# A change to a kernel

A Trainium2 kernel in raw Bass. Each change is traced through the code before it is run; then its result is given, and at the end why.

## The inputs

From the reference program:

~~~python
kernel_name = 'mk_macaron_d1_jaxref_r4_9d4e77'
~~~

The reference program's inputs, by name, type and shape:

~~~text
L0_attn_x: float32 [8, 512, 256]
L0_attn_weight: float32 [4096, 256]
L0_ffn_wqkv: float32 [2, 256, 1536]
L0_ffn_q_scale: float32 [2, 64]
L0_ffn_k_scale: float32 [2, 64]
L0_ffn_wo: float32 [2, 512, 256]
L0_ffn_ln_g: float32 [2, 256]
L0_ffn_ln_b: float32 [2, 256]
L0_ffn_w1: float32 [2, 256, 1364]
L0_ffn_b1: float32 [2, 1364]
L0_ffn_w2: float32 [2, 682, 256]
L0_ffn_b2: float32 [2, 256]
~~~

## The kernel

This version passes the check below. Parts that the changes do not touch are left out, as marked.

~~~python
from contextlib import ExitStack
import numpy as np
import concourse.bass as bass
from concourse import mybir
ALU = mybir.AluOpType
ACT = mybir.ActivationFunctionType
AX = mybir.AxisListType
F32 = mybir.dt.float32
F32R = mybir.dt.float32r
P = 128
B, N, D = 8, 512, 256
NT = N // P
KD = D // P
HEADS, DH = 8, 64
PAIRS = HEADS // 2
INNER = HEADS * DH
HID = int(D * 4 * 2 / 3)
FJ = HID // P
HR = HID - FJ * P
QK_SCALE = 8.0
EPS = 1e-5
LAYERS = 2
ROUNDS = LAYERS * B
GH = 16
GS = D // GH
GSCALE = float(GS) ** -0.5
MASKED = -1e37
PHASE1 = ("s0 g0 v0 a0 q1 u0 b1 k1 s1 g1 d1 Q0 a1 c0 v1 u1 q2 w0 g2 K0 b2 x0 l0 k2 a2 d2 u2 s2 w1 "
          "v2 g3 a3 c1 Q1 u3 q3 b3 w2 j0 K1 k3 g4 s3 Q2 a4 d3 u4 v3 c2 w3 c3 g5 K2 Q3 a5 K3 n0").split()
SLOTS = 12
AV_OUT = (5, 7, 9, 11)
PREP = 9
LATE = {-1: ["u5", "w4"], 0: ["w5"], 4: ["e0"], 7: ["y0"]}
W_SLOT = 10
W_SWITCH = 9
EARLY = {11: ["q0", "b0", "k0", "d0"]}
# ... lines 37 to 51 left out
def build_macaron(nc, x, g_w, wqkv, q_scale, k_scale, wo, ln_g, ln_b, w1, b1, w2, b2, tables, out):
    with ExitStack() as ctx, nc.allow_non_contiguous_dma(reason="vectors by feature"):
        build(nc, ctx, x, g_w, wqkv, q_scale, k_scale, wo, ln_g, ln_b, w1, b1, w2, b2, tables, out)
def build(nc, ctx, x, g_w, wqkv, q_scale, k_scale, wo, ln_g, ln_b, w1, b1, w2, b2, tables, out):
    def sb(name, shape, dt=F32, c=ctx):
        return c.enter_context(nc.sbuf_tensor(name, shape, dt))
    def sem(name):
        return ctx.enter_context(nc.semaphore(name))
    def need(eng, s, value):
        if isinstance(value, int) and value <= 0:
            return
        eng.wait_ge(s, value)
    def need_apart(eng, *waits):
        for s, v in waits:
            need(eng, s, v)
            eng.sem_inc(S["apart"], 1)
    def f32(ap):
        return ap.bitcast(F32)
    stream = nc.dram_tensor("stream", (2 * ROUNDS, N, D), F32, kind="Internal").ap()
    x_mid = nc.dram_tensor("x_mid", (2, B, N, D), F32, kind="Internal").ap()
    def tokens(ap, row):
        if isinstance(row, int):
            return ap[row].rearrange("(t p) d -> p t d", p=P)
        return ap[bass.ds(row, 1)].rearrange("o (t p) d -> p (o t) d", p=P)
# ... lines 76 to 82 left out
    wqkv_s = [sb(f"wqkv_{s}", [P, KD, 3 * INNER], F32R) for s in ("hi", "lo")]
    wo_s = [sb(f"wo_{s}", [P, PAIRS, D], F32R) for s in ("hi", "lo")]
    w1_s = [sb(f"w1_{s}", [P, KD, 2 * HID], F32R) for s in ("hi", "lo")]
    w2_s = [sb(f"w2_{s}", [P, FJ + 1, D], F32R) for s in ("hi", "lo")]
    probs = sb("probs", [P, 3, NT, 2 * P])
    flat = probs[:].rearrange("p a b c -> p a (b c)")
# ... lines 89 to 116 left out
    ssq = sb("ssq", [P, NT, 2 * HEADS], c=ffn_mem)
    rinv = sb("rinv", [P, NT, 2 * HEADS], c=ffn_mem)
    rq = sb("rq", [P, 2, NT, HEADS], c=ffn_mem)
    mx = sb("mx", [P, HEADS, NT], c=ffn_mem)
    nb = sb("nb", [P, HEADS, NT], c=ffn_mem)
    zs = sb("zs", [P, HEADS, NT], c=ffn_mem)
    rz = sb("rz", [P, HEADS, NT], c=ffn_mem)
    st = sb("st", [P, NT, 2, 6], c=ffn_mem)
    mv = sb("mv", [P, NT, 2], c=ffn_mem)
    ve = sb("ve", [P, NT], c=ffn_mem)
    rs = sb("rs", [P, NT], c=ffn_mem)
    ffn_mem.close()
    glb_mem = ExitStack()
    gw = [sb(f"gw_{s}", [P, GH * KD, D], F32R, glb_mem) for s in ("hi", "lo")]
    gx = [sb(f"gx{r}", [P, NT, D], c=glb_mem) for r in range(2)]
    flat_w1, flat_w2 = [[w_[:].rearrange("p k d -> p (k d)") for w_ in ws] for ws in (w1_s, w2_s)]
    gy0 = [sb(f"gy_{s}", [P, NT, D], F32R, glb_mem)[:] for s in ("hi", "lo")]
    gy = [gy0, [w_[:, 0:NT * D].rearrange("p (t d) -> p t d", d=D) for w_ in flat_w2]]
    goT = [[w_[:, r * KD * N:(r + 1) * KD * N].rearrange("p (c n) -> p c n", n=N) for w_ in flat_w1]
           for r in range(2)]
    ga = raw[:, 0:2 * NT * GH * GS].rearrange("p (s t h c g) -> p s t h c g", s=2, t=NT, h=GH // 4, c=4)
    gaT = [[w_[:, 2 * KD * N:2 * KD * N + N] for w_ in flat_w1], [w_[:, NT * D:NT * D + N] for w_ in flat_w2]]
    ge = sb("ge", [P, 4, N], c=glb_mem)
    ges = [sb(f"ge_{s}", [P, 4, N], F32R, glb_mem) for s in ("hi", "lo")]
    gz = sb("gz", [P, GH, NT], c=glb_mem)
    grz = sb("grz", [P, GH, NT], c=glb_mem)
    gst = sb("gst", [P, NT, 6], c=glb_mem)
    gmv = sb("gmv", [P, NT, 2], c=glb_mem)
    gve = sb("gve", [P, NT], c=glb_mem)
    grs = sb("grs", [P, NT], c=glb_mem)
    gn_wide = sb("gn", [P, 3 * INNER], c=glb_mem)
    gn = gn_wide[:, 0:NT * D].rearrange("p (t d) -> p t d", d=D)
    gout = sb("gout", [P, NT, D], c=glb_mem)
    glb_mem.close()
    psum = ctx.enter_context(nc.psum_tensor("psum", [P, 8, N], F32))
    RB = [psum[:, 0, :], psum[:, 1, :]]
    TB = [psum[:, 2, :], psum[:, 3, :]]
    AV = psum[:, 4, :]
    UB = psum[:, 5, :]
    PAIR = [AV, UB]
    ACC = [psum[:, 6, :], psum[:, 7, :]]
    names = """apart consts zeros x0_out x0_stats x0_var x0_rs x0_z stage
        w_in0 w_in1 w_hi w_lo w_small rope_ok bias_mm bias_ok
        x_in x_stored shift_in xold_in
        pe_z pe_qkv pe_qk_t pe_s pe_p pe_av pe_wo pe_n pe_w1 pe_w2
        act_x act_z act_sq act_v act_qk act_exp act_p act_av act_n act_gate act_u
        dve_z dve_rope dve_sum dve_ssq dve_v dve_rq dve_y dve_k dve_s dve_nb dve_rz dve_p dve_av dve_wo
        dve_st dve_mv dve_var dve_n dve_nlo dve_hid dve_w2
        pool_r pool_q pool_k pool_n pool_rs pool_u
        g_in g_sum g_out g_st g_mv g_var g_rs g_y g_yhi g_ylo g_pack g_t g_tc g_s g_exp g_hi g_lo g_o g_ohi g_olo
        g_rz g_w g_acc g_st2 g_mv2 g_var2 g_rs2 g_z""".split() + [f"x0_in{b}" for b in range(B)]
    S = {n: sem(n) for n in names}
    def stage_end(eng, k):
        eng.drain().then_inc(S["stage"], 1)
        eng.wait_ge(S["stage"], 5 * (k + 1))
    block = ctx.enter_context(nc.Block())
    NORM = "ljny"
    def rounds_before(n, m):
        return n if n is not None else (m // ROUNDS + 1) * ROUNDS
    F_STEPS = PHASE1 + sum(LATE.values(), [])
    def before(step, kinds):
        earlier = [x_ for x_ in PHASE1[:PHASE1.index(step)] if x_[0] in kinds]
        return earlier[-1] if earlier else None
    def rounds(eng, call, prep, early, a_round, start, w_a, last_f):
        n0 = call * ROUNDS
# ... lines 182 to 186 left out
        def one(n, odd, at, norm=True, feed=True, ahead=True, **kw):
            a_round(n, n - 2 if feed else None, n - 1 if norm else None, odd, ahead=ahead,
                    f_final=at >= B + 2, g_final=plain if at >= B + 1 else 0, nxt="loop0" if at < B else "loop1", **kw)
        one(n0, 0, 0, norm=False, feed=False, load=2 * call)
# ... lines 191 to 206 left out
    W_A, W_F = 3, 3
    G_CHUNKS = 8
    G_COLS = GH * KD // G_CHUNKS
    gate_hid_flat = gate_hid[:].rearrange("p a n -> p (a n)")
    def w_buf(k):
        if k % 2 == 0:
            return wbuf[:]
        if k == w_base(0) + 1:
            return raw[:, 0:3 * INNER]
        return gn_wide[:] if k == w_base(2) + 1 else gate_hid_flat[:, 0:3 * INNER]
    def g_buf(c):
        return (wbuf, raw[:, 2 * NT * GH * GS:])[c % 2][:, 0:G_COLS * D]
    def w_base(stage):
        return stage * (W_A + W_F) + (G_CHUNKS if stage >= 2 else 0)
    G_BASE = 2 * (W_A + W_F)
    CHUNK_DMAS = [1, 1, 1, 1, 1, 3] * 2 + [1] * G_CHUNKS + [1, 1, 1, 1, 1, 3] * 2
    def chunk_in(eng, k):
        eng.wait_ge(S[f"w_in{k % 2}"], 16 * sum(CHUNK_DMAS[k % 2:k + 1:2]))
    def weights_done(eng, k):
        eng.wait_ge(S["w_lo"], k)
    G_STEPS = GH * NT
    def sequences(eng, body):
        body(0, 0, "first")
        with eng.Fori(0, B // 2 - 1) as pair:
            body(2 * pair + 1, 1, "middle")
            body(2 * pair + 2, 0, "middle")
        body(B - 1, 1, "last")
    def steps(which, tail):
        return range(G_STEPS + (tail if which == "last" else 0))
    def back(b, r, which, k, lag):
        if k >= lag:
            return (b, r, k - lag) if k - lag < G_STEPS else (None, None, None)
        return (None, None, None) if which == "first" else (b - 1, 1 - r, k - lag + G_STEPS)
    LAG_O = 2
    LAG_W = LAG_O + NT
    LAG_OUT = 5 - (NT - 1)
    LAG_ADD = 11 - (NT - 1)
    LAG_END = LAG_ADD + 1
    TAIL = LAG_END + 4
    NEXT_ST, NEXT_VAR, NEXT_POW, NEXT_N, NEXT_HI, NEXT_LO = 24, 26, 26, 28, 30, 32
    W_G, W_NEXT = 3, 40
    END_ST, END_VAR, END_POW, END_N = LAG_END, LAG_END + 1, LAG_END + 1, LAG_END + 3
    @block.sync
    def _(sp):
        for b in range(B):
            sp.dma_start(x_all[:, b * NT:(b + 1) * NT, :], tokens(x, b)).then_inc(S[f"x0_in{b}"], 16)
        def chunk(k, dst_src):
            if k >= 2:
                sp.wait_ge(S["w_lo"], k - 1)
            for dst, src in dst_src:
                sp.dma_start(dst, src).then_inc(S[f"w_in{k % 2}"], 16)
        def w_qkv(stage):
            l, k = stage % LAYERS, w_base(stage)
            if stage:
                sp.wait_ge(S["dve_rope"], 2 * NT * B * stage)
                sp.wait_ge(S["dve_w2"], 2 * (B * stage - 2))
            sp.dma_start(rope[:], tables).then_inc(S["w_small"], 16)
            for i, ap in enumerate((q_scale, k_scale)):
                sp.dma_start(qks[:, i, :], ap[l:l + 1, :].to_broadcast([P, DH])).then_inc(S["w_small"], 16)
            for kt in range(KD):
                chunk(k + kt, [(w_buf(k + kt), wqkv[l, kt * P:(kt + 1) * P, :])])
        def w_o(stage):
            l, k = stage % LAYERS, w_base(stage)
            chunk(k + 2, [(w_buf(k + 2)[:, 0:PAIRS * D].rearrange("p (k d) -> p k d", d=D),
                           wo[l].rearrange("(k p) d -> p k d", p=P))])
        def w_a(stage):
            w_qkv(stage)
            w_o(stage)
        def w_f(stage):
            l, k = stage % LAYERS, w_base(stage) + W_A
            need(sp, S["dve_w2"], 2 * B * stage)
            sp.dma_start(lnp[:, 0, :], ln_g[l].rearrange("(k p) -> p k", p=P)).then_inc(S["w_small"], 16)
# ... lines 279 to 292 left out
        def start(stage):
            pass
# ... lines 295 to 301 left out
        def prep(n, stored):
            waits = [(S["pe_z"], KD * n), (S["act_x"], n)]
            if stored is not None:
                waits.append((S["x_stored"], stored))
            need_apart(sp, *waits)
            sp.dma_start(xnext[:], tokens(stream, n)).then_inc(S["x_in"], 16)
        def shift(m, xmid):
            sp.wait_ge(S["dve_wo"], 2 * m + 2)
            need(sp, S["pe_n"], KD * m)
            need(sp, S["dve_y"], m)
            sp.dma_start(nrm[1:P, :, P:D], xmid[0:P - 1, :, P:D]).then_inc(S["shift_in"], 16)
            sp.dma_start(nrm[0:1, 1:NT, P:D], xmid[P - 1:P, 0:NT - 1, P:D]).then_inc(S["shift_in"], 16)
        def x_old(m, call):
            need_apart(sp, (S["pe_n"], KD * (m + 1)))
            before_ = x if call == 0 else x_mid[1]
            sp.dma_start(nrm[:], tokens(before_, m - call * ROUNDS - B)).then_inc(S["xold_in"], 16)
        def keep(m, xmid, final, call):
            need_apart(sp, (S["dve_w2"], 2 * m + 2))
            if final:
                after = x_mid[0] if call == 0 else out
                sp.dma_start(tokens(after, m - call * ROUNDS - B), xmid[:]).then_inc(S["x_stored"], 16)
            else:
                sp.dma_start(tokens(stream, m + B), xmid[:]).then_inc(S["x_stored"], 16)
        for call in range(2):
            def a_round(n, f, g, odd, f_final, g_final, nxt, ahead, load=None, switch=None, fresh=None, call=call):
                if g is not None:
                    shift(g, xmids[1 - odd])
                if nxt:
                    prep(n + 1, 16 * (n - 2) if nxt == "loop0" else 16 * (n - 6))
                if g is not None and g_final:
                    x_old(g, call)
                if f is not None:
                    keep(f, xmids[odd], f_final, call)
                if load is not None:
                    w_f(load)
            def last_f(m, call=call):
                shift(m, xmids[1])
                x_old(m, call)
                keep(m - 1, xmids[0], True, call)
                keep(m, xmids[1], True, call)
                sp.wait_ge(S["x_stored"], 16 * (m + 1))
                stage_end(sp, 1 + 2 * call)
            rounds(sp, call, prep, lambda n, todo: None, a_round, start, w_a, last_f)
            if call == 0:
                sp.sem_inc(S["g_out"], 1)
                for b in range(2):
                    sp.dma_start(gx[b][:], tokens(x_mid[0], b)).then_inc(S["g_in"], 16)
                for c in range(G_CHUNKS):
                    chunk(G_BASE + c, [(g_buf(c).rearrange("p (k d) -> p k d", d=D),
                                        g_w[c * G_COLS * P:(c + 1) * G_COLS * P, :].rearrange("(k p) d -> p k d", p=P))])
                def store(b, r):
                    need_apart(sp, (S["g_acc"], NT * GH * (b + 1)))
                    sp.dma_start(tokens(x_mid[1], b), gx[r][:]).then_inc(S["g_sum"], 16)
                    need_apart(sp, (S["g_z"], b + 1))
                    sp.dma_start(tokens(stream, b + ROUNDS), gout[:]).then_inc(S["g_out"], 16)
                def sequence(b, r, which):
                    if which != "first":
                        store(b - 1, 1 - r)
                        if which != "last":
                            need_apart(sp, (S["g_sum"], 16 * b))
                            sp.dma_start(gx[1 - r][:], tokens(x_mid[0], b + 1)).then_inc(S["g_in"], 16)
                        else:
                            w_a(2)
                sequences(sp, sequence)
                store(B - 1, 1)
                sp.wait_ge(S["g_sum"], 16 * B)
                sp.wait_ge(S["g_out"], 16 * B + 1)
                stage_end(sp, 2)
    @block.gpsimd
    def _(pool):
        nc.gpsimd.memset(ident[:], 0.0)
        nc.gpsimd.memset(mask[:], 0.0)
        nc.gpsimd.memset(half0[:], -0.5)
        nc.gpsimd.memset(minus_half[:], -0.5).then_inc(S["consts"], 1)
        pool.wait_ge(S["consts"], 1)
        nc.gpsimd.affine_select(out=ident[:], in_=ident[:], compare_op=ALU.not_equal, fill=1.0, base=0,
# ... lines 378 to 383 left out
        for half in range(2):
            cols = slice(half * B * NT // 2, (half + 1) * B * NT // 2)
            pool.wait_ge(S["x0_var"], half + 1)
            nc.gpsimd.tensor_tensor(rs0[:, cols], ve0[:, cols], half0[:, cols], ALU.pow).then_inc(S["x0_rs"], 1)
        stage_end(pool, 0)
        def prep(n, stored):
            pass
        def start(stage):
            nc.gpsimd.memset(f32(v_s[0][:, :, :, DH:2 * DH]), 0.0)
            nc.gpsimd.memset(f32(v_s[1][:, :, :, DH:2 * DH]), 0.0).then_inc(S["zeros"], 1)
        def w_a(stage):
            pass
        def phase1(n, f, g, todo=PHASE1):
            for step in todo:
                kind, i = step[0], int(step[1])
                m = g if kind in NORM else f
                if kind == "b" and n is not None:
                    r = i % 2
                    pool.wait_ge(S["dve_rope"], 2 * (NT * n + i) + 1)
                    nc.gpsimd.tensor_tensor(m1[0][r], m1[0][r], m2[0], ALU.add).then_inc(S["pool_q"], 1)
                if kind == "d" and n is not None:
                    r = i % 2
                    pool.wait_ge(S["dve_rope"], 2 * (NT * n + i) + 2)
                    nc.gpsimd.tensor_tensor(m1[1][r], m1[1][r], m2[1], ALU.add).then_inc(S["pool_k"], 1)
                if kind == "s" and n is not None:
                    pool.wait_ge(S["dve_ssq"], NT * n + i + 1)
                    need(pool, S["act_exp"], HEADS * n)
                    nc.gpsimd.tensor_tensor(rinv[:, i, :], ssq[:, i, :], minus_half[:], ALU.pow
                                            ).then_inc(S["pool_r"], 1)
                if m is None:
                    continue
                if kind == "l":
                    pool.wait_ge(S["dve_var"], m + 1)
                    nc.gpsimd.tensor_tensor(rs[:], ve[:], minus_half[:, 0:NT], ALU.pow).then_inc(S["pool_rs"], 1)
                if kind == "u":
                    hr, s = (gate[:, i % 2, :], P) if i < FJ else (hid_r[0:HR + 1], HR + 1)
                    pool.wait_ge(S["act_u"], (FJ + 1) * m + i + 1)
                    nc.gpsimd.tensor_tensor(pT[1][0:s, i % 2, 0:N], hr, f32(pT[0][0:s, i % 2, 0:N]), ALU.subtract
                                            ).then_inc(S["pool_u"], 1)
        def early(n, todo):
            phase1(n, None, None, todo)
        def a_round(n, f, g, odd, f_final, g_final, nxt, ahead, load=None, switch=None, fresh=None):
            phase1(n, f, g)
            for s in range(-1, SLOTS):
# ... lines 428 to 435 left out
                for i in range(NT):
                    a = P if i == 0 else 0
                    last = nc.gpsimd.tensor_scalar(probs[:, h % 3, i, a:], probs[:, h % 3, i, a:], rz[:, h, i:i + 1],
                                                   1.0, ALU.mult, ALU.mult)
                last.then_inc(S["pool_n"], 1)
        for call in range(2):
            def last_f(m, call=call):
                phase1(None, m - 1, m, F_STEPS)
                phase1(None, m, None, F_STEPS)
                stage_end(pool, 1 + 2 * call)
            rounds(pool, call, prep, early, a_round, start, w_a, last_f)
            if call == 0:
                def power(s_in, s_out, b):
                    pool.wait_ge(S[s_in], b + 1)
                    nc.gpsimd.tensor_tensor(grs[:], gve[:], minus_half[:, 0:NT], ALU.pow).then_inc(S[s_out], 1)
                def sequence(b, r, which):
                    for k in steps(which, TAIL):
                        if k < G_STEPS:
                            pool.wait_ge(S["g_hi"], G_STEPS * b + k + 1)
                            if which != "first" or k >= 4:
                                pool.wait_ge(S["g_o"], KD * (G_STEPS * b + k - 3))
                            nc.gpsimd.tensor_tensor(ges[1][:, k % 4, :], ge[:, k % 4, :], f32(ges[0][:, k % 4, :]),
                                                    ALU.subtract).then_inc(S["g_lo"], 1)
                        if k == NEXT_POW and which != "last":
                            power("g_var", "g_rs", b + 1)
                        c, _, kk = back(b, r, which, k, END_POW)
                        if kk == G_STEPS - 1:
                            power("g_var2", "g_rs2", c)
                power("g_var", "g_rs", 0)
                sequences(pool, sequence)
                stage_end(pool, 2)
    @block.scalar
    def _(act):
        copy = nc.scalar.copy
        def split_hi(k, outs):
            chunk_in(act, k)
            for o, i, scale in outs:
                if scale is None:
                    last = copy(o, i)
                else:
                    last = nc.scalar.activation(o, i, ACT.Copy, scale=scale)
            last.then_inc(S["w_hi"], 1)
        def w_qkv(stage):
            k = w_base(stage)
            need(act, S["pe_qkv"], 12 * B * stage)
            for kt in range(KD):
                split_hi(k + kt, [(wqkv_s[0][:, kt, :], w_buf(k + kt), None)])
        def w_o(stage):
            k = w_base(stage)
            need(act, S["pe_wo"], PAIRS * B * stage)
            split_hi(k + 2, [(wo_s[0][:].rearrange("p k d -> p (k d)"), w_buf(k + 2)[:, 0:PAIRS * D], None)])
            weights_done(act, k + W_A)
        w_a = w_o
        def w_f(stage):
            k = w_base(stage) + W_A
            need(act, S["dve_w2"], 2 * B * stage)
            act.wait_ge(S["w_small"], 16 * (9 * stage + 9))
            for kt in range(KD):
                split_hi(k + kt, [(w1_s[0][:, kt, :], w_buf(k + kt)[:, 0:2 * HID], lnp[:, 0, kt:kt + 1])])
            v = w_buf(k + 2).rearrange("p (k d) -> p k d", d=D)
            split_hi(k + 2, [(w2_s[0][:, 0:FJ, :], v[:, 0:FJ, :], None),
                             (w2_s[0][0:HR + 1, FJ, :], v[0:HR + 1, FJ, :], None)])
            weights_done(act, k + W_F)
        def start(stage):
            weights_done(act, w_base(stage) + W_A)
        w_qkv(0)
        w_o(0)
        stage_end(act, 0)
        def prep(n, stored):
            need(act, S["pe_qkv"], 12 * n)
            for half in range(KD):
                act.wait_ge(S["pe_z"], KD * n + half + 1)
                if half == 0:
                    copy(hT[0][:, 0, :], RB[0]).then_inc(S["act_z"], 1)
                else:
                    copy(hT[0][:, 1, 1:N], RB[1][:, 0:N - 1]).then_inc(S["act_z"], 1)
        def phase1(n, f, g, todo=PHASE1):
            for step in todo:
                kind, i = step[0], int(step[1])
                m = g if kind in NORM else f
                if n is not None:
                    if kind == "x":
                        act.wait_ge(S["x_in"], 16 * (n + 1))
                        need(act, S["dve_wo"], 2 * n)
                        copy(xin[:], xnext[:]).then_inc(S["act_x"], 1)
                    if kind in "qk":
                        w = "qk".index(kind)
# ... lines 523 to 525 left out
                        else:
                            act.wait_ge(S["dve_sum"], 2 * (NT * n + i) - 1 + w)
                        nc.scalar.activation(sq[w], RB[(3 * i + w) % 2], ACT.Square).then_inc(S["act_sq"], 1)
                    if kind == "v":
                        act.wait_ge(S["pe_qkv"], 12 * n + 3 * i + 3)
                        need(act, S["pe_av"], HEADS * n)
                        copy(v_s[0][:, i].rearrange("p a (s d) -> p a s d", s=3)[:, :, ::2, :],
                             RB[(3 * i + 2) % 2].rearrange("p (a s d) -> p a s d", a=PAIRS, s=2)).then_inc(S["act_v"], 1)
                    if kind in "QK":
                        w = "QK".index(kind)
                        act.wait_ge(S["pe_qk_t"], 2 * (NT * n + i) + w + 1)
                        need(act, S["pe_s"], 2 * HEADS * n)
                        copy((qT, kT)[w][:, :, i * P:(i + 1) * P],
                             TB[(2 * i + w) % 2].rearrange("p (a q) -> p a q", a=PAIRS)).then_inc(S["act_qk"], 1)
                if m is not None:
                    if kind == "n":
                        need(act, S["pe_w1"], 12 * m)
                        for half in range(KD):
                            act.wait_ge(S["pe_n"], KD * m + half + 1)
                            copy(nT[0][:, half, :], TB[half]).then_inc(S["act_n"], 1)
                    if kind == "g":
                        s = P if i < FJ else HR
# ... lines 548 to 552 left out
                    if kind == "u":
# ... lines 554 to 559 left out
                        else:
                            act.wait_ge(S["pe_w2"], (FJ + 1) * m + i - 1)
                        copy(pT[0][0:s, i % 2, 0:N], hr).then_inc(S["act_u"], 1)
        def early(n, todo):
            phase1(n, None, None, todo)
        def a_round(n, f, g, odd, f_final, g_final, nxt, ahead, load=None, switch=None, fresh=None):
            phase1(n, f, g)
            for s in range(-1, SLOTS):
                if 0 <= s - 2 < HEADS:
                    h = s - 2
                    for half in range(2):
# ... lines 571 to 575 left out
                        w = 4 * P if half == 0 else 3 * P
                        copy(pT[0][:, h % 2, half * 4 * P:half * 4 * P + w], TB[half][:, 0:w]).then_inc(S["act_p"], 1)
                if s in AV_OUT:
                    p = AV_OUT.index(s)
                    act.wait_ge(S["pe_av"], HEADS * n + 2 * p + 2)
                    if p >= 2:
                        act.wait_ge(S["pe_wo"], PAIRS * n + p - 1)
                    copy(oT[0][:, p % 2, :], PAIR[p % 2]).then_inc(S["act_av"], 1)
                if 0 <= s < HEADS:
                    act.wait_ge(S["dve_nb"], HEADS * n + s + 1)
# ... lines 586 to 603 left out
        for call in range(2):
            def last_f(m, call=call):
                phase1(None, m - 1, m, F_STEPS)
                phase1(None, m, None, F_STEPS)
                stage_end(act, 1 + 2 * call)
            rounds(act, call, prep, early, a_round, start, w_a, last_f)
            if call == 0:
                def w_g(c):
                    split_hi(G_BASE + c, [(gw[0][:, c * G_COLS:(c + 1) * G_COLS, :].rearrange("p k d -> p (k d)"),
                                           g_buf(c), None)])
                def y_hi(b, r):
                    act.wait_ge(S["g_y"], b + 1)
                    need(act, S["g_o"], KD * G_STEPS * (b - 1))
                    copy(gy[r][0].rearrange("p t d -> p (t d)"), gn_wide[:, 0:NT * D]
                         ).then_inc(S["g_yhi"], 1)
                def turned(b, pp):
                    for side in range(2):
                        act.wait_ge(S["g_t"], GH * b + 2 * pp + side + 1)
                        need(act, S["g_s"], G_STEPS * b + 8 * (pp - 1))
                        copy(gaT[pp % 2][side], TB[side]).then_inc(S["g_tc"], 1)
                def sequence(b, r, which):
                    for k in steps(which, TAIL):
                        if k % 8 == 2 and k < G_STEPS:
                            pp = k // 8 + 1
                            if pp < GH // 2:
                                turned(b, pp)
                            elif which != "last":
                                turned(b + 1, 0)
                        if k < G_STEPS:
                            h, t = k // NT, k % NT
                            act.wait_ge(S["g_s"], G_STEPS * b + k + 1)
                            if which != "first" or k >= 4:
                                act.wait_ge(S["g_lo"], G_STEPS * b + k - 3)
                            nc.scalar.activation(ge[:, k % 4, :], RB[k % 2], ACT.Exp, scale=GSCALE,
                                                 accum_out=gz[:, h, t:t + 1]).then_inc(S["g_exp"], 1)
                        c, _, kk = back(b, r, which, k, LAG_OUT)
                        if kk is not None and kk % NT == NT - 1:
                            h = kk // NT
                            for half in range(KD):
                                act.wait_ge(S["g_o"], KD * (NT * (GH * c + h) + NT - 1) + half + 1)
                                need(act, S["g_w"], GH * c + h - 1)
                                copy(goT[h % 2][0][:, half, :], psum[:, 4 + half, :]).then_inc(S["g_ohi"], 1)
                        if k == NEXT_HI and which != "last":
                            y_hi(b + 1, 1 - r)
                        if which == "first" and k % 8 == W_G:
                            w_g(k // 8)
                        if which == "last" and k == W_NEXT:
                            w_qkv(2)
                            w_o(2)
                y_hi(0, 0)
                turned(0, 0)
                sequences(act, sequence)
                stage_end(act, 2)
    @block.vector
    def _(dve):
        V = nc.vector
        H0 = B * NT // 2
        for half in range(2):
            for b in range(half * B // 2, (half + 1) * B // 2):
                dve.wait_ge(S[f"x0_in{b}"], 16)
                for t in range(b * NT, (b + 1) * NT):
                    V.bn_stats(st0[:, t, :], x_all[:, t, :]).then_inc(S["x0_stats"], 1)
            dve.wait_ge(S["x0_stats"], H0 * (2 * half + 1))
            for t in range(half * H0, (half + 1) * H0):
                V.bn_aggr(mv0[:, t, :], st0[:, t, :]).then_inc(S["x0_stats"], 1)
            dve.wait_ge(S["x0_stats"], H0 * (2 * half + 2))
            cols = slice(half * H0, (half + 1) * H0)
            V.tensor_scalar(ve0[:, cols], mv0[:, cols, 1], EPS, None, ALU.add).then_inc(S["x0_var"], 1)
        def split_lo(k, outs):
            dve.wait_ge(S["w_hi"], k + 1)
            for lo, hi, i, scale in outs:
                if scale is None:
                    last = V.tensor_tensor(lo, i, f32(hi), ALU.subtract)
                else:
                    last = V.scalar_tensor_tensor(lo, i, scale, f32(hi), ALU.mult, ALU.subtract)
            last.then_inc(S["w_lo"], 1)
        def w_qkv(stage):
            k = w_base(stage)
            dve.wait_ge(S["w_small"], 16 * (9 * stage + 3))
            for i in range(2):
                V.tensor_tensor(rope[:, 2 * i], rope[:, 2 * i], qks[:, i].unsqueeze(1).to_broadcast([P, NT, DH]), ALU.mult)
                for half in range(2):
                    a, o = half * DH // 2, (1 - half) * DH // 2
                    last = V.tensor_tensor(rope[:, 2 * i + 1, :, a:a + DH // 2], rope[:, 2 * i + 1, :, a:a + DH // 2],
                                           qks[:, i, o:o + DH // 2].unsqueeze(1).to_broadcast([P, NT, DH // 2]), ALU.mult)
            last.then_inc(S["rope_ok"], 1)
            for kt in range(KD):
                split_lo(k + kt, [(wqkv_s[1][:, kt, :], wqkv_s[0][:, kt, :], w_buf(k + kt), None)])
            dve.wait_ge(S["rope_ok"], stage + 1)
        def w_o(stage):
            k = w_base(stage)
            flat_wo = [w[:].rearrange("p k d -> p (k d)") for w in wo_s]
            split_lo(k + 2, [(flat_wo[1], flat_wo[0], w_buf(k + 2)[:, 0:PAIRS * D], None)])
            if stage % LAYERS:
                weights_done(dve, k + W_A)
                V.memset(hid_r, 1.0)
        w_a = w_o
        def w_f(stage):
            k = w_base(stage) + W_A
            for kt in range(KD):
                split_lo(k + kt, [(w1_s[1][:, kt, :], w1_s[0][:, kt, :], w_buf(k + kt)[:, 0:2 * HID],
                                   lnp[:, 0, kt:kt + 1])])
            v = w_buf(k + 2).rearrange("p (k d) -> p k d", d=D)
            split_lo(k + 2, [(w2_s[1][:, 0:FJ, :], w2_s[0][:, 0:FJ, :], v[:, 0:FJ, :], None),
                             (w2_s[1][0:HR + 1, FJ, :], w2_s[0][0:HR + 1, FJ, :], v[0:HR + 1, FJ, :], None)])
            weights_done(dve, k + W_F)
            V.memset(hid_r, 1.0)
# ... lines 711 to 715 left out
        def start(stage):
            V.memset(f32(hT[0][:, 1, 0:1]), 0.0)
            V.memset(f32(hT[1][:, 1, 0:1]), 0.0)
            V.memset(hid_r, 1.0)
# ... lines 720 to 727 left out
        def prep(n, stored):
            for half in range(KD):
                dve.wait_ge(S["act_z"], KD * n + half + 1)
                a = half
                V.tensor_tensor(hT[1][:, half, a:N], RB[half][:, 0:N - a], f32(hT[0][:, half, a:N]), ALU.subtract
                                ).then_inc(S["dve_z"], 1)
# ... lines 734 to 832 left out
        def early(n, todo):
            phase1(n, None, None, 0, False, 0, todo)
# ... lines 835 to 892 left out
        for call in range(2):
            def last_f(m, call=call):
                phase1(None, m - 1, m, 0, True, B * (call + 1), F_STEPS)
                phase1(None, m, None, 1, True, 0, F_STEPS)
                stage_end(dve, 1 + 2 * call)
            rounds(dve, call, prep, early, a_round, start, w_a, last_f)
            if call == 0:
                def w_g(c):
                    g2 = [g[:, c * G_COLS:(c + 1) * G_COLS, :].rearrange("p k d -> p (k d)") for g in gw]
                    split_lo(G_BASE + c, [(g2[1], g2[0], g_buf(c), None)])
                def statistics(b, src, s_st, s_mv):
                    for t in range(NT):
                        last = V.bn_stats(gst[:, t, :], src[:, t, :])
                    last.then_inc(S[s_st], 1)
                    need_apart(dve, (S[s_st], b + 1))
                    for t in range(NT):
                        last = V.bn_aggr(gmv[:, t, :], gst[:, t, :])
                    last.then_inc(S[s_mv], 1)
                def variance(b, s_mv, s_var):
                    dve.wait_ge(S[s_mv], b + 1)
                    V.tensor_scalar(gve[:], gmv[:, :, 1], EPS, None, ALU.add).then_inc(S[s_var], 1)
                def normalise(b, dst, src, s_rs, done):
                    dve.wait_ge(S[s_rs], b + 1)
                    for t in range(NT):
                        last = V.tensor_scalar(dst[:, t, :], src[:, t, :], gmv[:, t, 0:1], grs[:, t:t + 1],
                                               ALU.subtract, ALU.mult)
                    last.then_inc(S[done], 1)
                def y_lo(b, r):
                    dve.wait_ge(S["g_yhi"], b + 1)
                    V.tensor_tensor(gy[r][1].rearrange("p t d -> p (t d)"), gn_wide[:, 0:NT * D],
                                    f32(gy[r][0].rearrange("p t d -> p (t d)")), ALU.subtract).then_inc(S["g_ylo"], 1)
                def pack(b, r, quarter):
                    dve.wait_ge(S["g_ylo"], b + 1)
                    need(dve, S["g_t"], GH * b + 4 * quarter)
                    cols = slice(quarter * 4 * GS, (quarter + 1) * 4 * GS)
                    for side, parts in enumerate(((0, 1, 0, 1), (0, 0, 1, 1))):
                        for c, part in enumerate(parts):
                            last = V.tensor_copy(ga[:, side, :, :, c, :],
                                                 f32(gy[r][part][:, :, cols]).rearrange("p t (h g) -> p t h g", g=GS))
                    last.then_inc(S["g_pack"], 1)
                def sequence(b, r, which):
                    for k in steps(which, TAIL):
                        if k < G_STEPS:
                            dve.wait_ge(S["g_exp"], G_STEPS * b + k + 1)
                            if which != "first" or k >= 4:
                                dve.wait_ge(S["g_o"], KD * (G_STEPS * b + k - 3))
                            V.tensor_copy(ges[0][:, k % 4, :], ge[:, k % 4, :]).then_inc(S["g_hi"], 1)
                        if k % 16 == 4 and k < G_STEPS:
                            quarter = k // 16 + 1
                            if quarter < 4:
                                pack(b, r, quarter)
                            elif which != "last":
                                pack(b + 1, 1 - r, 0)
                        c, _, kk = back(b, r, which, k, LAG_OUT)
                        if kk is not None and kk % NT == NT - 1:
                            h = kk // NT
                            V.reciprocal(grz[:, h, :], gz[:, h, :]).then_inc(S["g_rz"], 1)
                            for half in range(KD):
                                dve.wait_ge(S["g_ohi"], KD * (GH * c + h) + half + 1)
                                V.tensor_tensor(goT[h % 2][1][:, half, :], psum[:, 4 + half, :],
                                                f32(goT[h % 2][0][:, half, :]), ALU.subtract).then_inc(S["g_olo"], 1)
                        c, q, kk = back(b, r, which, k, LAG_ADD)
                        if kk is not None and kk % NT == NT - 1:
                            h = kk // NT
                            dve.wait_ge(S["g_w"], GH * c + h + 1)
                            dve.wait_ge(S["g_rz"], GH * c + h + 1)
                            need(dve, S["g_acc"], NT * (GH * c + h))
                            for t in range(NT):
                                V.scalar_tensor_tensor(gx[q][:, t, :], ACC[t // 2][:, (t % 2) * D:(t % 2 + 1) * D],
                                                       grz[:, h, t:t + 1], gx[q][:, t, :], ALU.mult, ALU.add
                                                       ).then_inc(S["g_acc"], 1)
                        c, q, kk = back(b, r, which, k, END_ST)
                        if kk == G_STEPS - 1:
                            dve.wait_ge(S["g_acc"], NT * GH * (c + 1))
                            statistics(c, gx[q], "g_st2", "g_mv2")
                        c, q, kk = back(b, r, which, k, END_VAR)
                        if kk == G_STEPS - 1:
                            variance(c, "g_mv2", "g_var2")
                        c, q, kk = back(b, r, which, k, END_N)
                        if kk == G_STEPS - 1:
                            dve.wait_ge(S["g_out"], 16 * c + 1)
                            normalise(c, gout, gx[q], "g_rs2", "g_z")
                        if which != "last":
                            if k == NEXT_ST:
                                dve.wait_ge(S["g_in"], 16 * (b + 2))
                                statistics(b + 1, gx[1 - r], "g_st", "g_mv")
                            if k == NEXT_VAR:
                                variance(b + 1, "g_mv", "g_var")
                            if k == NEXT_N:
                                normalise(b + 1, gn, gx[1 - r], "g_rs", "g_y")
                            if k == NEXT_LO:
                                y_lo(b + 1, 1 - r)
                        if which == "first" and k % 8 == W_G:
                            w_g(k // 8)
                        if which == "last" and k == W_NEXT:
                            w_qkv(2)
                            w_o(2)
                dve.wait_ge(S["g_in"], 16 * 2)
                statistics(0, gx[0], "g_st", "g_mv")
                variance(0, "g_mv", "g_var")
                normalise(0, gn, gx[0], "g_rs", "g_y")
                y_lo(0, 0)
                pack(0, 0, 0)
                sequences(dve, sequence)
                stage_end(dve, 2)
    @block.tensor
    def _(pe):
        mm, turn = nc.tensor.matmul, nc.tensor.transpose
        stage_end(pe, 0)
        def three(out_, lhs, rhs, start, stop, **kw):
            mm(out_, lhs[0], rhs[0], start=start, stop=False, **kw)
            mm(out_, lhs[1], rhs[0], start=False, stop=False, **kw)
            return mm(out_, lhs[0], rhs[1], start=False, stop=stop, **kw)
        def w_a(stage):
            weights_done(pe, w_base(stage) + KD)
        def start(stage):
            weights_done(pe, w_base(stage) + W_A)
        def biases(stage):
# ... lines 1011 to 1013 left out
            pe.wait_ge(S["w_small"], 16 * (9 * stage + 9))
            pe.wait_ge(S["dve_av"], PAIRS * (B * stage + stage % LAYERS) + 3)
            for j in range(FJ + 1):
                s = P if j < FJ else HR
                for c in range(2):
                    lo = HID * (1 - c) + j * P
                    for kt in range(KD):
                        last = mm(AV[0:s, 2 * j + c:2 * j + c + 1], w_buf(k + kt)[:, lo:lo + s],
                                  lnp[:, 1, kt:kt + 1], start=kt == 0, stop=kt == KD - 1, skip_group_check=True)
            last.then_inc(S["bias_mm"], 1)
        def prep(n, stored):
            pe.wait_ge(S["x_in"], 16 * (n + 1))
            for half in range(KD):
                if stored == "inside":
                    pe.wait_ge(S["dve_s"], 2 * (HEADS * n - 1) + half + 1)
                for t in range(NT):
                    last = turn(RB[half][:, t * P:(t + 1) * P], xnext[:, t, half * P:(half + 1) * P], ident[:])
                last.then_inc(S["pe_z"], 1)
        def phase1(n, f, g, todo=PHASE1):
            for step in todo:
                kind, i = step[0], int(step[1])
                m = g if kind in NORM else f
                if n is not None:
                    if kind in "qkv":
# ... lines 1038 to 1048 left out
                        for kt in range(KD):
                            last = three(RB[k % 2], [h[:, kt, i * P:(i + 1) * P] for h in hT],
                                         [x_[:, kt, w * INNER:(w + 1) * INNER] for x_ in wqkv_s],
                                         kt == 0, kt == KD - 1)
# ... lines 1053 to 1117 left out
        def early(n, todo):
            phase1(n, None, None, todo)
        def a_round(n, f, g, odd, f_final, g_final, nxt, ahead, load=None, switch=None, fresh=None):
            phase1(n, f, g)
            if load is not None and load % LAYERS == 0:
                pe.wait_ge(S["zeros"], load // LAYERS + 1)
            if fresh is not None:
                weights_done(pe, w_base(fresh) + W_A)
            for s in range(-1, SLOTS):
# ... lines 1127 to 1183 left out
                if s in AV_OUT:
# ... lines 1185 to 1188 left out
                    for t in range(NT):
                        last = three(ACC[t // 2][:, (t % 2) * D:(t % 2 + 1) * D],
                                     [o[:, p % 2, t * P:(t + 1) * P] for o in oT], [w_[:, p, :] for w_ in wo_s],
                                     p == 0 and t % 2 == 0, p == PAIRS - 1, skip_group_check=True)
                    last.then_inc(S["pe_wo"], 1)
# ... lines 1194 to 1198 left out
        for call in range(2):
            def last_f(m, call=call):
                phase1(None, m - 1, m, F_STEPS)
                phase1(None, m, None, F_STEPS)
                stage_end(pe, 1 + 2 * call)
            rounds(pe, call, prep, early, a_round, start, w_a, last_f)
            if call == 0:
                def turn_pair(b, pp):
                    pe.wait_ge(S["g_pack"], 4 * b + pp // 2 + 1)
                    for side in range(2):
                        need(pe, S["g_tc"], GH * b + 2 * (pp - 1) + side + 1)
                        for t in range(NT):
                            last = turn(TB[side][:, t * P:(t + 1) * P],
                                        ga[:, side, t, 2 * (pp % 2):2 * (pp % 2) + 2].rearrange("p h c g -> p (h c g)"),
                                        ident[:])
                        last.then_inc(S["g_t"], 1)
                def sequence(b, r, which):
                    for k in steps(which, TAIL):
                        if k % 8 == 1 and k < G_STEPS:
                            pp = k // 8 + 1
                            if pp < GH // 2:
                                turn_pair(b, pp)
                            elif which != "last":
                                turn_pair(b + 1, 0)
                        if k < G_STEPS:
                            h, t = k // NT, k % NT
                            rows = slice((h % 2) * 4 * GS, (h % 2 + 1) * 4 * GS)
                            if k % 8 == 0:
                                pe.wait_ge(S["g_tc"], GH * b + 2 * (h // 2) + 2)
                            if which != "first" or k >= 2:
                                pe.wait_ge(S["g_exp"], G_STEPS * b + k - 1)
                            mm(RB[k % 2], gaT[(h // 2) % 2][0][rows, t * P:(t + 1) * P], gaT[(h // 2) % 2][1][rows, :],
                               start=True, stop=True).then_inc(S["g_s"], 1)
                        c, q, kk = back(b, r, which, k, LAG_O)
                        if kk is not None:
                            h, t = kk // NT, kk % NT
                            pe.wait_ge(S["g_lo"], G_STEPS * c + kk + 1)
                            for half in range(KD):
                                if t == 0:
                                    need(pe, S["g_olo"], KD * (GH * c + h - 1) + half + 1)
                                three(psum[:, 4 + half, :], [y[:, t, half * P:(half + 1) * P] for y in gy[q]],
                                      [e[:, kk % 4, :] for e in ges], t == 0, t == NT - 1).then_inc(S["g_o"], 1)
                        c, _, kk = back(b, r, which, k, LAG_W)
                        if kk is not None and kk % NT == NT - 1:
                            h = kk // NT
                            need(pe, S["g_acc"], NT * (GH * c + h))
                            if which == "first":
                                weights_done(pe, G_BASE + h * KD // G_COLS + 1)
                            for half in range(KD):
                                pe.wait_ge(S["g_olo"], KD * (GH * c + h) + half + 1)
                                for t in range(NT):
                                    last = three(ACC[t // 2][:, (t % 2) * D:(t % 2 + 1) * D],
                                                 [o[:, half, t * P:(t + 1) * P] for o in goT[h % 2]],
                                                 [g[:, h * KD + half, :] for g in gw],
                                                 t % 2 == 0 and half == 0, half == KD - 1, skip_group_check=True)
                            last.then_inc(S["g_w"], 1)
                turn_pair(0, 0)
                sequences(pe, sequence)
                stage_end(pe, 2)
INPUTS = ["L0_attn_x", "L0_attn_weight", "L0_ffn_wqkv", "L0_ffn_q_scale", "L0_ffn_k_scale", "L0_ffn_wo",
          "L0_ffn_ln_g", "L0_ffn_ln_b", "L0_ffn_w1", "L0_ffn_b1", "L0_ffn_w2", "L0_ffn_b2"]
def kernel(**inputs):
    import concourse.bacc as bacc
    from concourse.bass_utils import run_bass_kernel_spmd
    nc = bacc.Bacc("TRN2", target_bir_lowering=False, num_devices=1)
    arrays, args = {}, []
    for name in INPUTS:
        a = np.ascontiguousarray(inputs[name])
        arrays[name] = a
        args.append(nc.dram_tensor(name, a.shape, mybir.dt.from_np(a.dtype), kind="ExternalInput").ap())
    arrays["rotary"] = rotary_tables()
    args.append(nc.dram_tensor("rotary", arrays["rotary"].shape, F32, kind="ExternalInput").ap())
    args.append(nc.dram_tensor("out", (B, N, D), F32, kind="ExternalOutput").ap())
# ... lines 1272 to 1275 left out
~~~

## The check

Each version is built for the chip and then run in the instruction-level simulator with its race detector on. The run must end, and the outputs must be finite and agree with the reference within bounds. A version can fail by a data race, a semaphore race, a deadlock, NaN or inf, wrong values, a read of memory that it has not written, or a refusal by the build. The simulator fills memory that was never written with NaN and refuses most reads of bytes that still belong to an earlier tile. The race detector takes semaphore waits and drains, with what follows from them, as order. Queue order serves between TensorE's matmuls and transposes, except in the row-tile case below; on another engine it does not order a compute instruction's write after an earlier compute instruction's read, whatever the distance. It also counts as data races, when nothing orders them, two engines on one PSUM bank and 32-partition quadrant, reads included; two matmuls from different row tiles of one tiling mode into one bank and quadrant; and two Pool instructions in which different Q7 cores both read or both write the same 16 partitions, the cores being counted from each operand's start partition. A wait on an engine's compute instruction covers its earlier compute instructions. Most reads of SBUF or PSUM bytes last written under another tensor's name are refused, padding included.

## Change 1, to the kernel above

~~~diff
--- before.py
+++ after.py
@@ -129,13 +129,15 @@
     glb_mem = ExitStack()
     gw = [sb(f"gw_{s}", [P, GH * KD, D], F32R, glb_mem) for s in ("hi", "lo")]
     gx = [sb(f"gx{r}", [P, NT, D], c=glb_mem) for r in range(2)]
-    flat_w1, flat_w2 = [[w_[:].rearrange("p k d -> p (k d)") for w_ in ws] for ws in (w1_s, w2_s)]
+    flat_wo, flat_w1, flat_w2 = [[w_[:].rearrange("p k d -> p (k d)") for w_ in ws] for ws in (wo_s, w1_s, w2_s)]
     gy0 = [sb(f"gy_{s}", [P, NT, D], F32R, glb_mem)[:] for s in ("hi", "lo")]
     gy = [gy0, [w_[:, 0:NT * D].rearrange("p (t d) -> p t d", d=D) for w_ in flat_w2]]
     goT = [[w_[:, r * KD * N:(r + 1) * KD * N].rearrange("p (c n) -> p c n", n=N) for w_ in flat_w1]
            for r in range(2)]
     ga = raw[:, 0:2 * NT * GH * GS].rearrange("p (s t h c g) -> p s t h c g", s=2, t=NT, h=GH // 4, c=4)
-    gaT = [[w_[:, 2 * KD * N:2 * KD * N + N] for w_ in flat_w1], [w_[:, NT * D:NT * D + N] for w_ in flat_w2]]
+    gaT = [flat_w1[1][:, 2 * KD * N:2 * KD * N + N], flat_w2[1][:, NT * D:NT * D + N]]
+    gaz = [[w_[:, side * N:(side + 1) * N] for side in range(2)] for w_ in flat_wo]
+    half_rows = [slice(side * P // 2, (side + 1) * P // 2) for side in range(2)]
     ge = sb("ge", [P, 4, N], c=glb_mem)
     ges = [sb(f"ge_{s}", [P, 4, N], F32R, glb_mem) for s in ("hi", "lo")]
     gz = sb("gz", [P, GH, NT], c=glb_mem)
@@ -163,7 +165,7 @@
         dve_z dve_rope dve_sum dve_ssq dve_v dve_rq dve_y dve_k dve_s dve_nb dve_rz dve_p dve_av dve_wo
         dve_st dve_mv dve_var dve_n dve_nlo dve_hid dve_w2
         pool_r pool_q pool_k pool_n pool_rs pool_u
-        g_in g_sum g_out g_st g_mv g_var g_rs g_y g_yhi g_ylo g_pack g_t g_tc g_s g_exp g_hi g_lo g_o g_ohi g_olo
+        g_zero g_in g_sum g_out g_st g_mv g_var g_rs g_y g_yhi g_ylo g_pack g_t g_tc g_s g_exp g_hi g_lo g_o g_ohi g_olo
         g_rz g_w g_acc g_st2 g_mv2 g_var2 g_rs2 g_z""".split() + [f"x0_in{b}" for b in range(B)]
     S = {n: sem(n) for n in names}
     def stage_end(eng, k):
@@ -244,7 +246,7 @@
     LAG_END = LAG_ADD + 1
     TAIL = LAG_END + 4
     NEXT_ST, NEXT_VAR, NEXT_POW, NEXT_N, NEXT_HI, NEXT_LO = 24, 26, 26, 28, 30, 32
-    W_G, W_NEXT = 3, 40
+    W_G, W_NEXT, W_NEXT_O = 3, 40, G_STEPS
     END_ST, END_VAR, END_POW, END_N = LAG_END, LAG_END + 1, LAG_END + 1, LAG_END + 3
     @block.sync
     def _(sp):
@@ -461,6 +463,10 @@
                         c, _, kk = back(b, r, which, k, END_POW)
                         if kk == G_STEPS - 1:
                             power("g_var2", "g_rs2", c)
+                for pair in gaz:
+                    nc.gpsimd.memset(f32(pair[0][half_rows[1], :]), 0.0)
+                    last = nc.gpsimd.memset(f32(pair[1][half_rows[0], :]), 0.0)
+                last.then_inc(S["g_zero"], 1)
                 power("g_var", "g_rs", 0)
                 sequences(pool, sequence)
                 stage_end(pool, 2)
@@ -483,6 +489,8 @@
         def w_o(stage):
             k = w_base(stage)
             need(act, S["pe_wo"], PAIRS * B * stage)
+            if stage == LAYERS:
+                act.wait_ge(S["g_s"], G_STEPS * B)
             split_hi(k + 2, [(wo_s[0][:].rearrange("p k d -> p (k d)"), w_buf(k + 2)[:, 0:PAIRS * D], None)])
             weights_done(act, k + W_A)
         w_a = w_o
@@ -617,10 +625,12 @@
                     copy(gy[r][0].rearrange("p t d -> p (t d)"), gn_wide[:, 0:NT * D]
                          ).then_inc(S["g_yhi"], 1)
                 def turned(b, pp):
-                    for side in range(2):
-                        act.wait_ge(S["g_t"], GH * b + 2 * pp + side + 1)
-                        need(act, S["g_s"], G_STEPS * b + 8 * (pp - 1))
-                        copy(gaT[pp % 2][side], TB[side]).then_inc(S["g_tc"], 1)
+                    act.wait_ge(S["g_t"], GH * b + 2 * pp + 1)
+                    need(act, S["g_s"], G_STEPS * b + 8 * (pp - 1))
+                    copy(gaz[pp % 2][0][half_rows[0], :], TB[0][half_rows[0], :])
+                    copy(gaz[pp % 2][1][half_rows[1], :], TB[0][half_rows[1], :]).then_inc(S["g_tc"], 1)
+                    act.wait_ge(S["g_t"], GH * b + 2 * pp + 2)
+                    copy(gaT[pp % 2], TB[1]).then_inc(S["g_tc"], 1)
                 def sequence(b, r, which):
                     for k in steps(which, TAIL):
                         if k % 8 == 2 and k < G_STEPS:
@@ -649,6 +659,7 @@
                             w_g(k // 8)
                         if which == "last" and k == W_NEXT:
                             w_qkv(2)
+                        if which == "last" and k == W_NEXT_O:
                             w_o(2)
                 y_hi(0, 0)
                 turned(0, 0)
@@ -986,6 +997,7 @@
                             w_g(k // 8)
                         if which == "last" and k == W_NEXT:
                             w_qkv(2)
+                        if which == "last" and k == W_NEXT_O:
                             w_o(2)
                 dve.wait_ge(S["g_in"], 16 * 2)
                 statistics(0, gx[0], "g_st", "g_mv")
@@ -1222,12 +1234,11 @@
                                 turn_pair(b + 1, 0)
                         if k < G_STEPS:
                             h, t = k // NT, k % NT
-                            rows = slice((h % 2) * 4 * GS, (h % 2 + 1) * 4 * GS)
                             if k % 8 == 0:
                                 pe.wait_ge(S["g_tc"], GH * b + 2 * (h // 2) + 2)
                             if which != "first" or k >= 2:
                                 pe.wait_ge(S["g_exp"], G_STEPS * b + k - 1)
-                            mm(RB[k % 2], gaT[(h // 2) % 2][0][rows, t * P:(t + 1) * P], gaT[(h // 2) % 2][1][rows, :],
+                            mm(RB[k % 2], gaz[(h // 2) % 2][h % 2][:, t * P:(t + 1) * P], gaT[(h // 2) % 2],
                                start=True, stop=True).then_inc(S["g_s"], 1)
                         c, q, kk = back(b, r, which, k, LAG_O)
                         if kk is not None:
@@ -1253,6 +1264,7 @@
                                                  t % 2 == 0 and half == 0, half == KD - 1, skip_group_check=True)
                             last.then_inc(S["g_w"], 1)
                 turn_pair(0, 0)
+                pe.wait_ge(S["g_zero"], 1)
                 sequences(pe, sequence)
                 stage_end(pe, 2)
 INPUTS = ["L0_attn_x", "L0_attn_weight", "L0_ffn_wqkv", "L0_ffn_q_scale", "L0_ffn_k_scale", "L0_ffn_wo",
~~~

### Trace

1. The hunks in order.
- `flat_wo` is added. `gaT` shrinks to two lo-weight views (`flat_w1[1]`, `flat_w2[1]`). `gaz[pair][side]` is columns `side*512:(side+1)*512` of `wo_s[pair]`. `half_rows` = 0:64, 64:128.
- New semaphore `g_zero`.
- `W_NEXT_O = G_STEPS` = 64.
- Pool: four memsets into `gaz`, the last increments `g_zero`.
- ACT `w_o`: at stage 2 waits `g_s >= 512`.
- ACT `turned`: `TB[0]` is copied in two halves into `gaz`, `TB[1]` into `gaT`.
- ACT and DVE: `w_o(2)` moves from k = 40 to k = 64 of the last sequence.
- PE: the score matmul takes a 128-row `gaz` and a full `gaT`; banks `RB` unchanged.
- PE: `pe.wait_ge(S["g_zero"], 1)` before `sequences`.

2. Shapes. `wo_s` is `[P, PAIRS, D]`, so a flat row holds 4*256 = 1024 elements and the two sides 0:512 and 512:1024 fit exactly. `flat_w1[1]` has 2*2*682 = 2728 columns; `gaT[0]` spans 2048:2560, above `goT` at 0:2048. `flat_w2[1]` has 6*256 = 1536; `gaT[1]` spans 1024:1536, above `gy[1]`. No new allocation. `steps("last", TAIL)`: `LAG_ADD` = 8, `LAG_END` = 9, `TAIL` = 13, so k runs to 76 and k = 64 is reached.

3. Values. Before, head h contracted rows `(h % 2) * 64` onward of both sides. Now lhsT is `gaz[pp % 2][h % 2]` with pp = h // 2. Side 0 holds `TB[0]` rows 0:64, and `pair[0][half_rows[1], :]` is zeroed; side 1 holds rows 64:128, and `pair[1][half_rows[0], :]` is zeroed. The zero rows multiply the other head's rows of `gaT`, which `copy(gaT[pp % 2], TB[1])` writes on all 128 partitions with finite data. The sum equals the old one. No copy touches the zero halves, so they last all eight sequences.

4. Legality. The memsets go through `f32(...)` on SBUF, the form of `memset(f32(v_s[0]...))` that matmuls then read as F32R. Two start at partition 64 with 64 rows, a quadrant boundary. The second copy reads PSUM 64:128 and writes SBUF 64:128, F32R output. Both matmul operands are F32R, start at partition 0, K = 128, N = 512, one bank. All bytes are written and read under the names `wo_hi` and `wo_lo`.

5. Do the new writes to `wo_s` meet the last `pe_wo` matmuls of call 0? Every engine runs `stage_end(eng, 1 + 2 * call)` in `last_f`: a drain, then `stage >= 5 * 2`. The memsets and `turned(0, 0)` come after `rounds(...)`. The call of `last_f` lies in the left-out part of `rounds`; the printed barrier is the order, and it precedes these writes.

6. The four Pool memsets against each other. The check counts two Pool instructions in which different Q7 cores both write the same 16 partitions, cores counted from each operand's start partition. In order:
- M1: `wo_hi`, columns 0:512, partitions 64:128, start 64.
- M2: `wo_hi`, columns 512:1024, partitions 0:64, start 0.
- M3: `wo_lo`, columns 0:512, partitions 64:128, start 64.
- M4: `wo_lo`, columns 512:1024, partitions 0:64, start 0.
Counted from the start, each uses cores 0 to 3. M1 and M3 put core 0 on partitions 64:80, core 1 on 80:96, and so on: the same core per group. M2 and M4 likewise on 0:64. M1 against M2 shares no partition. Among the four there is no conflict.

7. The neighbour after them: `power("g_var", "g_rs", 0)`, which is `tensor_tensor(grs[:], gve[:], minus_half[:, 0:NT], ALU.pow)`. It starts at partition 0 and writes `grs` on all 128 partitions, so partitions 64:80 are written by core 4, 80:96 by core 5, 96:112 by core 6, 112:128 by core 7. M1 and M3 wrote those groups with cores 0, 1, 2, 3. Different cores write the same 16 partitions. The rule as stated names partitions, not bytes or tensors, so `grs` and `wo_s` being distinct does not exempt the pair.

8. Is there an order between M1/M3 and that `power`? The only wait between them is `pool.wait_ge(S[s_in], b + 1)` with `g_var >= 1`. DVE raises it in `variance(0, "g_mv", "g_var")`, after `g_in >= 32` and `statistics(0, ...)`. That chain runs through SP's loads and DVE only; nothing in it waits on `g_zero` or any Pool increment after the barrier. `g_zero` is awaited by PE alone: `pe.wait_ge(S["g_zero"], 1)`. Pool never waits on it. The Trainium skill's page GPSIMD Engine Reference warns that consecutive Pool instructions are no barrier between the Q7 cores: a core starts the next instruction once its own share is done. So queue order does not serve, and the pair M3 and `power` is unordered. The later `tensor_tensor(ges[1]...)` at k = 0 waits `g_hi >= 1`, which follows `g_exp`, `g_s` and PE's `g_zero` wait, so that one is covered.

9. ACT copies against the memsets. The copies write `gaz[0][0]` rows 0:64 and `gaz[0][1]` rows 64:128; the memsets write the opposite halves. The bytes are disjoint. PE reads both after `g_tc >= 2` and `g_zero >= 1`, which covers M1 to M4.

10. Counts in `turned`. `g_tc` still rises twice per pair; the first increment sits on the second copy and covers the first. PE refills `TB[side]` after `g_tc >= 16b + 2(pp - 1) + side + 1`: for b = 0, pp = 1 these are 1 and 2. Overwriting `gaz[pp % 2]`: b = 0, pp = 2 waits `g_s >= 8`, the eight matmuls of pair 0; pp = 7 waits 48, pair 5 being steps 40 to 47; `turned(1, 0)` waits 56, pair 6. The single `need` stands before all three copies, `gaT` included. `TB[0]` and `TB[1]` are different banks, each read after its `g_t` value.

11. `w_o(2)` overwriting `gaz`. ACT waits `g_s >= 512`, the last score matmul (b = 7, k = 63), before writing `wo_s[0]`. DVE writes `wo_s[1]` after `w_hi >= k + 3`, raised by that ACT copy. Both follow the last read.

12. Deadlock at k = 64? PE's step 63 needs `g_exp >= 510`, given at ACT's k = 61. ACT at k = 64 first finds kk = 62 for `LAG_OUT` = 2, no copy, then runs `w_o(2)` and waits `w_lo >= 23`. DVE at k = 64 has kk = 62, 56, 55, 54, 52, none triggering a block, and goes straight to `split_lo(22)`. Its k = 63 work needs head 13's `g_w`, which rests on ACT copies at k = 57. SP's chunk 22 needs `w_lo >= 21`, given at k = 40. The chain resolves.

13. Weighing. Values, shapes and semaphore counts close on printed lines, and so does the reuse of `wo_s`, apart from the call of `last_f`. The open item is steps 7 and 8: Pool memsets starting at partition 64, followed by a full-height Pool write with no wait that follows from them. It is absent from the ordering on every schedule and comes at the start of the global stage. If the detector applied the core rule only to shared bytes, the version would pass, with `g_zero` closing the riskiest read. By the rule as worded, the forecast is a data race between the `gaz` memsets and `power`.

Verdict before the run: it fails with a data race (chance of passing: 35 in 100).

### Result

The version failed with a data race.

~~~text
RaceCondition: Serialization hazard (Pool instruction with Q7 core 0 writing SBUF partitions 64-79 then Pool instruction with Q7 core 4 writing SBUF partitions 64-79): the earlier instruction is Pool instruction #835 and engine Pool is only synchronized with Pool instructions through #832 when the current instruction issues; two Q7 cores both reading, or both writing, the same 16 SBUF partitions at the same time can corrupt data and hang the Pool engine (seen on trn2 hardware). Make the Pool engine wait for the earlier instruction's completion before it issues the current one.
Earlier instruction:
I-2350 :  PL Memset out=[dt.float32@wo_lo_set+65536:[[1024, 64], [1, 512]]] mode=Const constant=0 
Current instruction:
I-2353 :  PL TensorTensor wait:S[g_var]>=1 out=[dt.float32@grs_set:[[4, 128], [1, 4]]] in=[dt.float32@gve_set:[[4, 128], [1, 4]], dt.float32@minus_half_set:[[16, 128], [1, 4]]] op=AluOpType.pow  update:S[g_rs]++1
~~~

## Trying a fix

Steps 7 and 8 found it. Instruction #835 is M3, the `wo_lo` memset, with core 0 on partitions 64-79; the current instruction is `power` writing `grs` with core 4. Its `g_var` wait covers no memset. Pool needs its own wait on `g_zero`.

~~~diff
--- before.py
+++ after.py
@@ -468,4 +468,5 @@
                     last = nc.gpsimd.memset(f32(pair[1][half_rows[0], :]), 0.0)
                 last.then_inc(S["g_zero"], 1)
+                pool.wait_ge(S["g_zero"], 1)
                 power("g_var", "g_rs", 0)
                 sequences(pool, sequence)
~~~

The increment on M4 covers all four memsets, so the added wait orders M1 and M3 before `power`. The memsets wait for nothing, so no deadlock arises, and PE's wait for the same value stands. The remaining risk is a fault hidden by this early stop: the half-height copies, the full-height score matmul, or `w_o(2)` at k = 64. Steps 9 to 12 support these, so passing is likely. Chance of passing: 88 in 100.

The patched version passed the check.

The pass confirms that a Pool wait on `g_zero` closes the reported pair. The patch cures the fault and keeps the whole change; it was not run on a chip. It gives up any overlap of `power` with the memsets, M4 included, although M2 and M4 conflict with nothing there. With the two partition-64 memsets issued first, an increment and a wait on the second of them would order just the conflicting writes.

## Why change 1 failed

The check decides by 16-partition groups and by cores counted from each operand's start partition. The Trainium skill's page GPSIMD Engine Reference agrees that consecutive Pool instructions are no barrier between cores. The message says that the pattern can corrupt data and hang Pool on trn2; no chip run is shown. Before the change, no Pool instruction stood between the call of `rounds` and this `power`.

The trace in hindsight. Steps 7 and 8 decided it, and they hold. One sentence is too wide: step 4's "All bytes are written and read under the names `wo_hi` and `wo_lo`" holds for `gaz` only, since `gaT` is written and read under `w1_lo` and `w2_lo`; this changes nothing in the outcome. The message settles the doubt of step 13: the core rule goes by partitions, since `wo_lo` and `grs` share no bytes. Step 5 rested on the call of `last_f` in the left-out part of `rounds`; Pool's synchronization up to just before the memsets likely reflects that barrier. The run of the patched version showed no second fault, with the lines of steps 3, 10, 11 and 12 unchanged.

To carry over. When a change adds a Pool instruction, map cores to 16-partition groups, counted from each operand's start partition, for it and for the Pool instructions before and after it that are not yet ordered with it, even on a different tensor. Where different cores both read or both write the same 16 partitions, check that a wait or a drain puts the earlier instruction's completion before the later one.
